# A change to a kernel

A Trainium2 kernel in raw Bass. Each change is traced through the code before it is run; then its result is given, and at the end why.

## The inputs

The reference program's inputs, by name, type and shape:

~~~text
L0_attn_query: float32 [2, 1024, 128]
L0_attn_Wq: float32 [128, 128]
L0_attn_Wk: float32 [128, 128]
L0_attn_Wv: float32 [128, 128]
L0_attn_Wo: float32 [128, 128]
L0_attn_lambda_q1: float32 [4]
L0_attn_lambda_k1: float32 [4]
L0_attn_lambda_q2: float32 [4]
L0_attn_lambda_k2: float32 [4]
L0_attn_subln_w: float32 [8]
L0_ffn_W1: float32 [512, 128]
L0_ffn_b1: float32 [512]
L0_ffn_W2: float32 [128, 512]
L0_ffn_b2: float32 [128]
L0_ffn_scale: float32 []
L0_c: float32 [2, 128]
L0_wmod: float32 [128, 768]
L1_attn_wq_w: float32 [128, 128]
L1_attn_wq_b: float32 [128]
L1_attn_wk_w: float32 [128, 128]
L1_attn_wk_b: float32 [128]
L1_attn_wv_w: float32 [128, 128]
L1_attn_wv_b: float32 [128]
L1_attn_wo_w: float32 [128, 128]
L1_attn_wo_b: float32 [128]
L1_ffn_W_r: float32 [128, 128]
L1_ffn_W_k: float32 [128, 128]
L1_ffn_W_v: float32 [128, 128]
L1_ffn_mu_r: float32 [128]
L1_ffn_mu_k: float32 [128]
L1_c: float32 [2, 128]
L1_wmod: float32 [128, 768]
L2_attn_w_kv_down: float32 [128, 128]
L2_attn_w_kv_up: float32 [128, 2048]
L2_attn_w_q: float32 [128, 1024]
L2_attn_w_out: float32 [1024, 128]
L2_ffn_router_w: float32 [64, 128]
L2_ffn_e_bias: float32 [64]
L2_ffn_gate_w: float32 [64, 128, 64]
L2_ffn_up_w: float32 [64, 128, 64]
L2_ffn_down_w: float32 [64, 64, 128]
L2_ffn_sh_gate_w: float32 [128, 256]
L2_ffn_sh_up_w: float32 [128, 256]
L2_ffn_sh_down_w: float32 [256, 128]
L2_c: float32 [2, 128]
L2_wmod: float32 [128, 768]
L3_attn_Wq: float32 [128, 128]
L3_attn_Wk: float32 [128, 128]
L3_attn_Wv: float32 [128, 128]
L3_attn_Wo: float32 [128, 128]
L3_attn_norm_const: float32 [1, 16, 1, 1]
L3_ffn_W1: float32 [512, 128]
L3_ffn_b1: float32 [512]
L3_ffn_W2: float32 [128, 512]
L3_ffn_b2: float32 [128]
L3_ffn_scale: float32 []
L3_c: float32 [2, 128]
L3_wmod: float32 [128, 768]
~~~

## The kernel

This version passes the check below. Parts that the changes do not touch are left out, as marked.

~~~python
import math
import numpy as np
import concourse.bass as bass
from concourse import mybir
from contextlib import ExitStack
F32 = mybir.dt.float32
BF16 = mybir.dt.bfloat16
ALU = mybir.AluOpType
ACT = mybir.ActivationFunctionType
X_AXIS = mybir.AxisListType.X
C = 128
B = 2
# ... lines 13 to 32 left out
    def __init__(self, sp=None, pool=None, pe=None, act=None, dve=None):
        self.sp, self.pool, self.pe, self.act, self.dve = sp, pool, pe, act, dve
# ... lines 35 to 61 left out
class NormSems:
    def __init__(self, nc):
        sem = lambda n: nc.alloc_semaphore("norm_" + n)
# ... lines 65 to 68 left out
class SetupSems:
    def __init__(self, nc):
        sem = lambda n: nc.alloc_semaphore("setup_" + n)
# ... lines 72 to 75 left out
        sb = lambda n, s, d=F32: nc.alloc_sbuf_tensor(n + "_res", s, d)
# ... lines 77 to 127 left out
        sb = lambda n, s: ctx.enter_context(nc.sbuf_tensor("mod_" + n, s, F32))
# ... lines 129 to 180 left out
    S = R.setup_sems
# ... lines 182 to 190 left out
        for sem, dst, src in loads:
            sp.dma_start(dst, src).then_inc(sem, 16)
    def late_sp(sp):
        for sem, dst, src in late_loads:
# ... lines 195 to 211 left out
    return Programs(sp=on_sp, pool=on_pool, act=on_act, dve=on_dve), Programs(sp=late_sp)
# ... lines 213 to 217 left out
        S = R.norm_sems
# ... lines 219 to 222 left out
        S.rows = self.n0
    def centre(self, pe, c):
        R, S = self.R, self.R.norm_sems
# ... lines 226 to 229 left out
        R, S = self.R, self.R.norm_sems
# ... lines 231 to 233 left out
        R, S = self.R, self.R.norm_sems
# ... lines 235 to 245 left out
        R, S = self.R, self.R.norm_sems
# ... lines 247 to 249 left out
        R, S = self.R, self.R.norm_sems
# ... lines 251 to 263 left out
        return Programs(sp=self.on_sp, pool=self.pool_program, act=self.on_act)
# ... lines 265 to 269 left out
    S = R.norm_sems
# ... lines 271 to 338 left out
def decay_programs(R, W):
# ... lines 340 to 347 left out
    def on_dve(dve):
# ... lines 349 to 351 left out
        dve.reciprocal(R.decay[:], R.decay[:]).then_inc(step, 1)
# ... lines 353 to 357 left out
def project_stage(nc, R, ctx, W, A, layer, join, modulation, last_chunk=None):
    pre = f"pj{layer}"
    bias = A.mask
    sb = lambda n, s, d=F32: ctx.enter_context(nc.sbuf_tensor(pre + n, s, d))
# ... lines 362 to 365 left out
    sem = lambda n: nc.alloc_semaphore(pre + n)
    scaled, qk, part1, rested, part2, part3, vp = (
        sem(n) for n in ("scaled", "qk", "part1", "rested", "part2", "part3", "vp"))
# ... lines 369 to 371 left out
    S, n0 = R.norm_sems, R.norm_sems.rows
# ... lines 373 to 565 left out
    return Programs(sp=on_sp, pool=on_pool, pe=on_pe, act=on_act, dve=on_dve)
def softmax_stage(nc, R, ctx, W, A):
# ... lines 568 to 571 left out
    sb = lambda n, s, d=F32: ctx.enter_context(nc.sbuf_tensor(pre + n, s, d))
    sem = lambda n: nc.alloc_semaphore(pre + n)
# ... lines 574 to 592 left out
    logged, inverted, divided, last_rec = (sem(n) for n in ("logged", "inverted", "divided", "last_rec"))
# ... lines 594 to 631 left out
    def on_sp(sp):
# ... lines 633 to 640 left out
        for n in range(2 * PAIRS - 1):
# ... lines 642 to 646 left out
            sp.wait_ge(inverted, n + 1)
# ... lines 648 to 806 left out
    def on_act(act):
# ... lines 808 to 815 left out
        def invert(n):
            act.wait_ge(logged, n + 1)
            act.activation(packed[:, n % 2, :], packed[:, n % 2, :], ACT.Exp, scale=-1.0).then_inc(inverted, 1)
# ... lines 819 to 892 left out
    return Programs(sp=on_sp, pool=on_pool, pe=on_pe, act=on_act, dve=on_dve)
# ... lines 894 to 916 left out
def diff_out_stage(nc, R, ctx, W, A, join):
    sb = lambda n, s, d=F32: ctx.enter_context(nc.sbuf_tensor("do_" + n, s, d))
    sem = lambda n: nc.alloc_semaphore("do_" + n)
# ... lines 920 to 922 left out
    picked, copied, squared, ms, deviated, inverted, spread, normed, proj, done = (
        sem(n) for n in ("picked", "copied", "squared", "ms", "dev", "inverted", "spread", "normed", "proj", "done"))
# ... lines 925 to 928 left out
    def on_pe(pe):
# ... lines 930 to 940 left out
        pe.wait_ge(inverted, 1)
# ... lines 942 to 955 left out
        pe.wait_ge(inverted, 2)
# ... lines 957 to 966 left out
    def on_act(act):
        def invert(i, rows):
# ... lines 969 to 971 left out
            act.activation(dev[rows, 1, :], dev[rows, 0, :], ACT.Exp, scale=-0.5).then_inc(inverted, 1)
# ... lines 973 to 1002 left out
def value_out_stage(nc, R, ctx, W, A, join):
    lift = ctx.enter_context(nc.sbuf_tensor("o1lift", [C, B], F32))
    proj, lifted, done = (nc.alloc_semaphore("o1" + n) for n in ("proj", "lifted", "done"))
# ... lines 1006 to 1051 left out
def out_stage(nc, R, ctx, W, layer, half, name, rhs, parts, w, ready, join):
    proj, done = (nc.alloc_semaphore(name + n) for n in ("proj", "done"))
# ... lines 1054 to 1081 left out
def lora_stage(nc, R, ctx, W, layer, rows, join):
    pre = f"ff{layer}"
    sb = lambda n, s, d=F32: ctx.enter_context(nc.sbuf_tensor(pre + n, s, d))
    sem = lambda n: nc.alloc_semaphore(pre + n)
# ... lines 1086 to 1093 left out
        sem(n) for n in ("turned", "copied", "spread", "outer", "eff", "up", "act", "down", "lifted", "done"))
# ... lines 1095 to 1097 left out
    S, n0 = R.norm_sems, rows.n0
# ... lines 1099 to 1215 left out
def mix_stage(nc, R, ctx, W, rows, join):
    sb = lambda n, s, d=F32: ctx.enter_context(nc.sbuf_tensor("mx_" + n, s, d))
    sem = lambda n: nc.alloc_semaphore("mx_" + n)
# ... lines 1219 to 1225 left out
        sem(n) for n in ("inv", "part", "mix", "prod", "sig", "relu", "sqd", "vprod", "step", "done"))
    join.ready = [(done, c + 1) for c in range(NC)]
    S, n0 = R.norm_sems, rows.n0
    def on_pe(pe):
        pe.wait_ge(W.loaded, W.count)
        for c in range(NC):
            if c < 2:
                pe.wait_ge(S.logged, n0 + 2 * c + 2)
            for i in range(2):
                pe.wait_ge(mix, 2 * c + i + 1)
                pe.matmul(R.ps[:, 2 * (c % 2) + i, :], w[:, i, :], mixed[:, i, c, :], start=True, stop=True)\
                  .then_inc(prod, 1)
            if c == 1:
                pe.wait_ge(sig, 2)
                pe.wait_ge(relu, 2)
        for c in range(NC):
            pe.wait_ge(sqd, c + 1)
            pe.matmul(R.ps[:, 4 + c, :], w[:, 2, :], k2[:, c, :], start=True, stop=True).then_inc(vprod, 1)
        for c in range(NC):
            join.norm.centre(pe, c)
            if c:
                join.norm.variance(pe, c - 1)
        join.norm.variance(pe, NC - 1)
    def on_act(act):
        for c in range(NC):
            act.wait_ge(prod, 2 * c + 1)
            act.activation(r[:, c, :], R.ps[:, 2 * (c % 2), :], ACT.Sigmoid).then_inc(sig, 1)
            act.wait_ge(prod, 2 * c + 2)
            act.activation(k[:, c, :], R.ps[:, 2 * (c % 2) + 1, :], ACT.Relu).then_inc(relu, 1)
    def on_dve(dve):
        dve.wait_ge(W.loaded, W.count)
        dve.tensor_scalar(mu[:, 2:4], mu[:, 0:2], -1.0, 1.0, ALU.mult, ALU.add).then_inc(inv, 1)
        dve.wait_ge(inv, 1)
        for c in range(NC):
            b, t = chunk(c)
            if c:
                rows.apply(dve, c)
            dve.wait_ge(S.out, n0 + c + 1)
            before = R.h[:, b, 3 + t.start:3 + t.stop]
            for i in range(2):
                dve.tensor_scalar(own[:, i, c, :], h_chunk(R, c), mu[:, i:i + 1], None, ALU.mult).then_inc(part, 1)
                dve.wait_ge(part, 2 * c + i + 1)
                dve.scalar_tensor_tensor(mixed[:, i, c, :], before, mu[:, 2 + i:3 + i], own[:, i, c, :],
                                         ALU.mult, ALU.add).then_inc(mix, 1)
        for c in range(NC):
            dve.wait_ge(relu, c + 1)
            dve.tensor_tensor(k2[:, c, :], k[:, c, :], k[:, c, :], ALU.mult).then_inc(sqd, 1)
        for c in range(NC):
            b, t = chunk(c)
            dve.wait_ge(vprod, c + 1)
            dve.wait_ge(sqd, c + 1)
            dve.scalar_tensor_tensor(k[:, c, :], R.ps[:, 4 + c, :], mod_cols(R, 1, 1, b)[2], r[:, c, :],
                                     ALU.mult, ALU.mult).then_inc(step, 1)
            dve.wait_ge(step, c + 1)
            dve.tensor_tensor(R.x[:, b, t], R.x[:, b, t], k[:, c, :], ALU.add).then_inc(done, 1)
        for c in range(NC):
            join.norm.apply(dve, c)
    return Programs(pe=on_pe, act=on_act, dve=on_dve)
def latent_stage(nc, R, W, lat):
    w = W.down
    prod, done = (nc.alloc_semaphore("lt_" + n) for n in ("prod", "done"))
    S, n0 = R.norm_sems, R.norm_sems.rows
    def on_pe(pe):
        pe.wait_ge(W.loaded, W.count)
        for c in range(NC):
            pe.wait_ge(S.out, n0 + c + 1)
            pe.matmul(R.ps[:, c, :], w[:], h_chunk(R, c), start=True, stop=True).then_inc(prod, 1)
    def on_act(act):
        for c in range(NC):
            b, t = chunk(c)
            act.wait_ge(prod, c + 1)
            act.activation(lat[:, b, t], R.ps[:, c, :], ACT.Copy).then_inc(done, 1)
    return Programs(pe=on_pe, act=on_act)
def causal_stage(nc, R, ctx, W, dram, lat, y):
    pre = "ca"
    sb = lambda n, s, d=F32: ctx.enter_context(nc.sbuf_tensor(pre + n, s, d))
    sem = lambda n: nc.alloc_semaphore(pre + n)
    w, late = W.qkv, R.xc[:].rearrange("p c t -> p (c t)")[:, 0:T]
    q, k = sb("q", [128, 2, B, T]), sb("k", [128, 2, B, T])
    v = sb("v", [128, 2, B, 8, C])
    p = [sb("p_short", [128, 2, CW]), sb("p_long", [128, 2, T])]
# ... lines 1307 to 1313 stand in the diff
    w_loaded = [sem("w_loaded0"), sem("w_loaded1")]
    s_full, max_done, exp_done = sem("s_full"), sem("max_done"), sem("exp_done")
    t_full, t_a, t_d = sem("t_full"), sem("t_a"), sem("t_d")
    pv_done, pv_out, inv_done, y_done = sem("pv_done"), sem("pv_out"), sem("inv_done"), sem("y_done")
    W.y_done = y_done
    STEPS = HEADS // 2
    PIECES = 12
    HALVES = (slice(0, PH), slice(PH, 2 * PH))
    PER_STEP = 8
    PER_BATCH = PER_STEP // B
    PAIRS = STEPS * PER_STEP
    def place(n):
        return n // PER_STEP, n % PER_STEP // PER_BATCH, n % PER_BATCH
    def row_tile(n, long):
        return 7 - place(n)[2] if long else place(n)[2]
    def ends_batch(n):
        return n % PER_BATCH == PER_BATCH - 1
    def turns(n, heads, long):
        return [("turn", n, long, heads, half) for half in range(2)]
    def short_turns(n):
        return turns(n, (0, 1), 0)
    def long_turns(n, hh):
        return turns(n, (hh,), 1)
    def pieces(n):
        hp, j = n // PER_STEP, n % PER_STEP
        if hp + 1 == STEPS or j >= PIECES // 2:
            return []
        return [(hp + 1, 2 * j + i) for i in range(2)]
    groups = [("project", 0, m) for m in range(PIECES)]
    groups += short_turns(0) + [("project", *x) for x in pieces(0)]
    for n in range(PAIRS):
        groups += long_turns(n, 0) + long_turns(n, 1)
        if n + 1 < PAIRS:
            groups += short_turns(n + 1) + [("project", *x) for x in pieces(n + 1)]
    number = {what: g for g, what in enumerate(groups)}
    def bank_of(what):
        return 4 + number[what] % 2
    def moved(g):
        return g // 2 + 1
    def scores_of(n, long):
        return 2 * (2 * n + long)
    def last_turn(n, long):
        return number[long_turns(n, 1)[-1] if long else short_turns(n)[-1]]
    def on_sp(sp):
        def load_weights(hp):
            sp.wait_ge(t_full, number["project", hp - 2, PIECES - 1] + 1)
            for i, n in enumerate(("q", "k", "v")):
                sp.dma_start(w[:, hp % 2, i, :], dram[f"L2_w{n}"][:, hp * C:(hp + 1) * C]).then_inc(w_loaded[hp % 2], 16)
# ... lines 1362 to 1370 stand in the diff
                sp.dma_start(rrow[PH * hh:PH * hh + PH, :].rearrange("p (t q) -> p t q", q=128),
                             r_dram[b:b + 1, hh::2, :].broadcast_to([PH, 8, 128])).then_inc(r_in, 16)
        sp.dma_start(late[:, T - 128:T], dram["late"]).then_inc(W.late_loaded, 16)
        load_weights(2)
        for hp in range(STEPS):
            for b in range(B):
                spread(hp * B + b)
            if hp + 3 < STEPS:
                load_weights(hp + 3)
    def on_pe(pe):
        def settled(g):
            pe.wait_ge(t_a, moved(g))
            if g % 2:
                pe.wait_ge(t_d, moved(g))
        def open_bank(what):
            g = number[what]
            if g >= 2:
                pe.wait_ge(t_d if g % 2 else t_a, moved(g - 2))
            return bank_of(what)
        def project(hp, m):
            if m == 0 and hp >= 2:
                pe.wait_ge(w_loaded[hp % 2], 48 * (hp // 2))
            bank = open_bank(("project", hp, m))
            if m < 8:
                b, t = chunk(m % 4)
                for cols in HALVES:
                    last = pe.matmul(R.ps[cols, bank, :], w[:, hp % 2, m // 4, cols], h_chunk(R, m) if m < 4 else lat[:, b, t],
                                     start=True, stop=True)
                last.then_inc(t_full, 1)
                return
            b, t = chunk(m - 8)
            for i in range(4):
                for cols in HALVES:
                    first = t.start + i * 128 + cols.start
                    last = pe.matmul(R.ps[cols, bank, i * C:(i + 1) * C], lat[:, b, first:first + PH],
                                     w[:, hp % 2, 2, :], start=True, stop=True)
            last.then_inc(t_full, 1)
        def score_part(n, long, c, bank, cols):
            hp, b, j = place(n)
            tb = row_tile(n, long)
            for hh in range(2):
                rows = HALVES[hh]
                last = pe.matmul(R.ps[:, 2 * hh + bank, 0:cols], q[rows, hp % 2, b, tb * 128:(tb + 1) * 128],
                                 k[rows, hp % 2, b, c * CW:c * CW + cols], start=True, stop=True)
                if not long or c:
                    last.then_inc(s_full, 1)
        def short_score(n):
            if n % PER_STEP == 0:
                settled(number["project", n // PER_STEP, 7])
            if n:
                pe.wait_ge(max_done, scores_of(n, 0))
            score_part(n, 0, 0, 1, (row_tile(n, 0) + 1) * 128)
        def long_score_first(n):
            score_part(n, 1, 0, 0, CW)
        def long_score_rest(n):
            pe.wait_ge(max_done, scores_of(n, 1))
            score_part(n, 1, 1, 1, (row_tile(n, 1) + 1) * 128 - CW)
        def turn(pair):
            _t, n, long, heads, _half = pair[0]
            banks = [open_bank(what) for what in pair]
            pe.wait_ge(exp_done, scores_of(n, long) + heads[-1] + 1)
            blocks = [(hh, s) for hh in heads for s in range(row_tile(n, long) + 1)]
            for i, (hh, s) in enumerate(blocks):
                for bank, rows in zip(banks, HALVES):
                    last = pe.transpose(R.ps[:, bank, i * PH:(i + 1) * PH], p[long][rows, hh, s * 128:(s + 1) * 128],
                                        R.ident[rows, rows])
                    if i + 1 == len(blocks):
                        last.then_inc(t_full, 1)
        def product(n, long):
            hp, b, j = place(n)
            tb = row_tile(n, long)
            settled(last_turn(n, long))
            if not long and n % PER_STEP == 0:
                settled(number["project", hp, PIECES - 1])
            if j == 0 and n >= PER_BATCH:
                pe.wait_ge(pv_out, 2 * (n // PER_BATCH) - 1 + long)
            for s in range(tb + 1):
                for hh in range(2):
                    last = pe.matmul(R.ps[PH * hh:PH * hh + PH, 6 + tb // 4, (tb % 4) * 128:(tb % 4 + 1) * 128],
                                     v[:, hp % 2, b, s, PH * hh:PH * hh + PH], pT[long][:, hh, s, :],
# ... lines 1451 to 1475 left out
                product(n + 1, 0)
    def projected(hp, m):
        if m < 8:
            b, t = chunk(m % 4)
            return (q if m < 4 else k)[:, hp % 2, b, t], PH ** -0.5 if m < 4 else 1.0
        b, t = chunk(m - 8)
        s = t.start // 128
        return v[:, hp % 2, b, s:s + 4, :].rearrange("p s c -> p (s c)"), 1.0
    def turned(what, src):
        _t, n, long, heads, half = what
        blocks = row_tile(n, long) + 1
        dst = pT[long][:, heads[0]:heads[-1] + 1, 0:blocks, HALVES[half]]
        return dst, src[:, 0:len(heads) * blocks * PH].rearrange("p (h s t) -> p h s t", h=len(heads), t=PH)
    def on_act(act):
        def move(what):
            bank = bank_of(what)
            act.wait_ge(t_full, number[what] + 1)
            if what[0] == "project":
                dst, scale = projected(*what[1:])
                act.activation(dst, R.ps[:, bank, :], ACT.Copy, scale=scale).then_inc(t_a, 1)
            else:
                act.activation(*turned(what, R.ps[:, bank, :]), ACT.Copy).then_inc(t_a, 1)
        def exponential(n, long, hh):
            _h, b, _j = place(n)
            tb = row_tile(n, long)
            a = scores_of(n, long) + hh
            act.wait_ge(max_done, a + 1)
            row = p[long][:, hh, 0:(tb + 1) * 128]
            act.activation(row, row, ACT.Exp, bias=nm[:, a % 4:a % 4 + 1], scale=-1.0, accum_out=rs[:, b, tb, hh:hh + 1]).then_inc(exp_done, 1)
        def take(n):
            hp, b, _j = place(n)
            act.wait_ge(pv_done, 2 * n + 2)
            for th in range(2):
                act.activation(y[:, hp, b, th * CW:(th + 1) * CW], R.ps[:, 6 + th, :], ACT.Copy).then_inc(pv_out, 1)
        for m in range(0, PIECES, 2):
            move(("project", 0, m))
        exponential(0, 0, 0)
        exponential(0, 0, 1)
        move(short_turns(0)[0])
        exponential(0, 1, 0)
        move(("project", *pieces(0)[0]))
        exponential(0, 1, 1)
        for n in range(PAIRS):
            move(long_turns(n, 0)[0])
            if n + 1 < PAIRS:
                exponential(n + 1, 0, 0)
                exponential(n + 1, 0, 1)
            move(long_turns(n, 1)[0])
            if n + 1 < PAIRS:
                move(short_turns(n + 1)[0])
                exponential(n + 1, 1, 0)
            if ends_batch(n):
                take(n)
            if n + 1 < PAIRS:
                exponential(n + 1, 1, 1)
                for x in pieces(n + 1)[0:1]:
                    move(("project", *x))
    def on_dve(dve):
        def move(what):
            bank = bank_of(what)
            dve.wait_ge(t_full, number[what] + 1)
            if what[0] == "project":
                dst, scale = projected(*what[1:])
                dve.tensor_scalar(dst, R.ps[:, bank, :], scale, None, ALU.mult).then_inc(t_d, 1)
            else:
                dve.tensor_copy(*turned(what, R.ps[:, bank, :])).then_inc(t_d, 1)
        def maximum(n, long, hh):
            tb = row_tile(n, long)
            a = scores_of(n, long) + hh
            dve.wait_ge(s_full, a + 1)
            if a >= 4:
                dve.wait_ge(exp_done, a - 3)
            cols = (tb + 1) * 128
            if long:
                src = R.ps[:, 2 * hh:2 * hh + 2, :].rearrange("p a c -> p (a c)")[:, 0:cols]
            else:
                src = R.ps[:, 2 * hh + 1, 0:cols]
            dve.tensor_tensor_reduce(p[long][:, hh, 0:cols], src, late[:, T - cols:T], -1.0, LARGEST,
                                     ALU.add, ALU.min, nm[:, a % 4:a % 4 + 1]).then_inc(max_done, 1)
        def invert(n):
# ... lines 1556 to 1563 stand in the diff
        maximum(0, 0, 0)
        maximum(0, 0, 1)
        maximum(0, 1, 0)
        move(short_turns(0)[1])
        maximum(0, 1, 1)
        move(("project", *pieces(0)[1]))
        for n in range(PAIRS):
            if n + 1 < PAIRS:
                maximum(n + 1, 0, 0)
            move(long_turns(n, 0)[1])
            if n + 1 < PAIRS:
                maximum(n + 1, 0, 1)
            move(long_turns(n, 1)[1])
            if ends_batch(n):
                invert(n)
            if n + 1 < PAIRS:
                maximum(n + 1, 1, 0)
                move(short_turns(n + 1)[1])
                maximum(n + 1, 1, 1)
                for x in pieces(n + 1)[1:2]:
                    move(("project", *x))
    def on_pool(pool):
        pool.memset(late[:, 0:T - 128], 0.0).then_inc(W.late_loaded, 1)
        for n in range(PER_BATCH - 1, PAIRS, PER_BATCH):
            hp, b, _j = place(n)
            pool.wait_ge(r_in, 32 * (n // PER_BATCH + 1))
            for th in range(2):
                pool.wait_ge(pv_out, 2 * (n // PER_BATCH) + th + 1)
                own = y[:, hp, b, th * CW:(th + 1) * CW]
                pool.tensor_tensor(own, own, rrow[:, th * CW:(th + 1) * CW], ALU.mult).then_inc(y_done, 1)
    return Programs(sp=on_sp, pool=on_pool, pe=on_pe, act=on_act, dve=on_dve)
def moe_stage(nc, R, ctx, W, dram, rows, join):
    sb = lambda n, s, d=F32: ctx.enter_context(nc.sbuf_tensor("ex_" + n, s, d))
    sem = lambda n: nc.alloc_semaphore("ex_" + n)
    w_dram = nc.dram_tensor("ex_w_dram", [E, N], F32, kind="Internal").ap()
    wT = sb("wT", [B * E, T])
    wb = sb("wb", [128, 2, N])
    rw, bias, before, shw = W.rw, W.bias, W.before, W.shw
    score = sb("score", [128, TB, E])
    sbias = sb("sbias", [128, TB, E])
    hi, lo = sb("hi", [128, TB * GRP, 4]), sb("lo", [128, TB * GRP, 4])
    t1, t2 = sb("t1", [128, TB * GRP, 4]), sb("t2", [128, TB * GRP, 4])
    grp = sb("grp", [128, TB, GRP])
    eq = sb("eq", [128, TB, GRP * GRP])
    rank = sb("rank", [128, TB, GRP])
    limit = sb("limit", [128, TB, GRP])
    paired = sb("paired", [128, TB // B, B, E])
    masked = sb("masked", [128, TB, E])
    left = sb("left", [128, TB, E])
    top = sb("top", [128, TB, 8])
    tot = sb("tot", [128, TB])
    prod, scored, routed, top_step, weighed, turned, out_a, out_d = (
        sem(n) for n in ("prod", "scored", "step", "top", "weighed", "turned", "out_a", "out_d"))
    w_stored = [sem("w_stored0"), sem("w_stored1")]
    shs, shu, shh = sb("shs", [C, 2, CW]), sb("shu", [C, 2, CW]), sb("shh", [C, 2, CW])
    sh_g, sh_u, sh_silu, sh_copied, sh_hid, sh_down = (
        sem("sh_" + n) for n in ("g", "u", "silu", "copied", "hid", "down"))
    SH = 2 * NC
    SH_FIRST = 7
    wg, wu, wd = W.wg, W.wu, W.wd
    s = sb("s", [C, 2, CW])
    su = sb("su", [C, 2, CW])
    hid = sb("hid", [C, 4, CW])
    ld = [sem("ld0"), sem("ld1")]
    w_ld = [sem("w_ld0"), sem("w_ld1")]
    w_first = [sem("w_first0"), sem("w_first1")]
    g_full, silu_done, u_full, su_done, hid_done, d_done, res_done = (
        sem(n) for n in ("g_full", "silu", "u_full", "su", "hid", "d", "res"))
    G_BANK, U_BANK = 4, 5
    STEPS = EP // 2
    join.ready = [(res_done, c + 1) for c in range(NC)]
    def on_sp(sp):
        def load(pair, slot):
            sp.dma_start(wg[:, slot, :], dram["ex_gate"][bass.ds(pair * C, C), :]).then_inc(ld[slot], 16)
            sp.dma_start(wu[:, slot, :], dram["ex_up"][bass.ds(pair * C, C), :]).then_inc(ld[slot], 16)
            sp.dma_start(wd[:, slot, :], dram["ex_down"][bass.ds(pair * C, C), :]).then_inc(ld[slot], 16)
        def load_routed(pair, slot):
            for e in range(2):
                sp.dma_start(wb[e * EH:(e + 1) * EH, slot, :],
                             w_dram[bass.ds(pair * 2 + e, 1), :].broadcast_to([EH, N])).then_inc(w_ld[slot], 16)
# ... lines 1644 to 1669 left out
    S, n0 = R.norm_sems, rows.n0
# ... lines 1671 to 1765 left out
    def on_dve(dve):
# ... lines 1767 to 1826 left out
        after(dve.reciprocal(tot[:], tot[:]))
# ... lines 1828 to 1863 left out
    return Programs(sp=on_sp, pool=on_pool, pe=on_pe, act=on_act, dve=on_dve)
def linear_stage(nc, R, ctx, W, attn):
    sb = lambda n, s, d=F32: ctx.enter_context(nc.sbuf_tensor("la_" + n, s, d))
    sem = lambda n: nc.alloc_semaphore("la_" + n)
# ... lines 1868 to 1876 left out
        sem(n) for n in ("kvp", "v_copied", "k_copied", "k_squared", "k_sum", "k_floor", "k_root", "k_inverted", "k_hat", "outer",
                         "masked", "att", "done"))
    S, n0 = R.norm_sems, R.norm_sems.rows
# ... lines 1880 to 2020 left out
    return Programs(sp=on_sp)
# ... lines 2022 to 2126 left out
        W.before = W.add("before", [128, GRP * GRP], dram["before"].broadcast_to([128, GRP * GRP]))
# ... lines 2128 to 2235 left out
~~~

## The check

Each version is built for the chip and then run in the instruction-level simulator with its race detector on. The run must end, and the outputs must be finite and agree with the reference within bounds. A version can fail by a data race, a semaphore race, a deadlock, NaN or inf, wrong values, a read of memory that it has not written, or a refusal by the build. The simulator fills memory that was never written with NaN and refuses most reads of bytes that still belong to an earlier tile.

## Change 1, to the kernel above

~~~diff
--- before.py
+++ after.py
@@ -1307,7 +1307,8 @@
     pT = [sb("pT_short", [128, 2, 4, 128]), sb("pT_long", [128, 2, 8, 128])]
     nm = sb("nm", [128, 4])
     rs = sb("rs", [128, B, 8, 2])
-    rinv = sb("rinv", [128, B, 8, 2])
+    rinv = sb("rinv", [128, B, 32])
+    rturn = sb("rturn", [128, B, 32])
     rrow = sb("rrow", [128, T])
     r_dram = nc.dram_tensor(pre + "r_dram", [B, 16, 128], F32, kind="Internal").ap()
     r_out, r_in = sem("r_out"), sem("r_in")
@@ -1362,9 +1363,9 @@
         def spread(m):
             b = m % B
             sp.wait_ge(inv_done, m + 1)
-            sp.dma_start(r_dram[b].rearrange("a q -> q a"), rinv[:, b].rearrange("p t h -> p (t h)"),
-                         allow_slow_non_contiguous=True).then_inc(r_out, 16)
-            sp.wait_ge(r_out, 16 * (m + 1))
+            for i in range(4):
+                sp.dma_start(r_dram[b][:, 32 * i:32 * i + 32], rturn[32 * i:32 * i + 16, b]).then_inc(r_out, 16)
+            sp.wait_ge(r_out, 64 * (m + 1))
             if m:
                 sp.wait_ge(y_done, 2 * m)
             for hh in range(2):
@@ -1556,8 +1557,10 @@
             b = place(n)[1]
             dve.wait_ge(exp_done, scores_of(n, 1) + 2)
             if n >= 2 * PER_BATCH:
-                dve.wait_ge(r_out, 16 * (n // PER_BATCH - 1))
-            dve.reciprocal(rinv[:, b], rs[:, b]).then_inc(inv_done, 1)
+                dve.wait_ge(r_out, 64 * (n // PER_BATCH - 1))
+            dve.reciprocal(rinv[:, b, 0:16], rs[:, b].rearrange("p t h -> p (t h)"))
+            dve.transpose(rturn[:, b], rinv[:, b]).then_inc(inv_done, 1)
+        dve.memset(rinv[:], 1.0)
         dve.wait_ge(W.late_loaded, 17)
         for m in range(1, PIECES, 2):
             move(("project", 0, m))
~~~

### Trace

1. The diff, in order.
- Hunk 1: `rinv` goes from `[128, B, 8, 2]` to `[128, B, 32]`; a new SBUF buffer `rturn` `[128, B, 32]` is added.
- Hunk 2: in `spread`, one strided store of `rinv` into `r_dram[b]` becomes four stores of `rturn[32 * i:32 * i + 16, b]`; the `r_out` wait goes from 16 to 64 per trip.
- Hunk 3: in `invert`, the `r_out` threshold goes to 64, `reciprocal` writes columns 0:16 and loses its increment, and `dve.transpose` into `rturn` carries `inv_done`. An unsignalled `dve.memset(rinv[:], 1.0)` opens the Vector program.

2. Space. The old `rinv` took 2·16·4 = 128 bytes per partition. The new one takes 2·32·4 = 256, and `rturn` another 256. Growth is 384 bytes per partition. The total cannot be formed from the printed lines, but this growth is small.

3. Does the index map hold? `rs[:, b]` is `[128, 8, 2]`, flattened to 16 columns a = 2·t + h, matching `rinv[:, b, 0:16]` at `[128, 16]`. The Trainium skill's VectorE page says that the Vector transpose works on independent 32×32 blocks, so `rturn[32i + a, b, q] = rinv[32i + q, b, a]`. The rows 32i to 32i+15 therefore hold a = 0..15 for queries 32i..32i+31. Store i = 0 writes `r_dram[b][:, 0:32]` from partitions 0..15, and store i = 3 writes columns 96:128 from partitions 96..111. Both sides are `[16, 32]`. The old layout `[a, q]` is reproduced. The readers `r_dram[b:b + 1, hh::2, :]` still get 8 rows t for head hh. Values agree.

4. Are the transpose operands legal and fully written? Source and destination are both `[128, 32]` F32 in SBUF, dimensions divisible by 32, starting on partition 0. Columns 16:32 of each `rinv[:, b]` are written by the opening memset under that name, and columns 0:16 by the reciprocal. Rows 16..31 of each `rturn` quadrant receive the 1.0 padding and are never stored. No unwritten byte reaches DRAM.

5. The semaphore counts. `r_out` now gains 4·16 = 64 per `spread`. For m = 0 the wait is 64, for m = 1 it is 128, and for m = 2 it is 192. `sp` waits out all four stores before the loads and before the next `spread`, so stores of two trips never overlap on `r_out`. The full 64 cannot be reached with any of the four unfinished, since each gives at most 16. `inv_done` still rises once per `invert`, so `sp.wait_ge(inv_done, m + 1)` matches. `r_in` stays at 32 per trip and `on_pool` waits for 32·(m + 1), unchanged.

6. Reuse of `rturn[:, b]`. PER_BATCH is 4. `invert` runs at n = 3, 7, 11, and so on, which are m = 0, 1, 2. At n = 11 the test `n >= 8` holds and the wait is 64·(2 − 1) = 64, which means that the stores of m = 0, same b = 0, are finished. At n = 15 it is 128, covering m = 1. At m = 0 and 1 each slot is fresh. The same wait sits before both Vector instructions. `sp` issued those stores after `inv_done`, so the old transpose's read of `rinv[:, b]` is also over before the new reciprocal writes it. This reuse closes.

7. Can the cycle through `sp` deadlock? The Vector wait at m asks for stores of m − 2, which need `inv_done` of m − 2 and, through `sp` order, the end of earlier spreads, which depend on `y_done` of earlier products. None of these depends on the Vector work of m. No new cycle appears.

8. The two adjacent Vector instructions in `invert`:
`dve.reciprocal(rinv[:, b, 0:16], ...)`
`dve.transpose(rturn[:, b], rinv[:, b]).then_inc(inv_done, 1)`
At n = 3, b = 0: the reciprocal writes columns 0:16 of `rinv[:, 0]` on all 128 partitions, and the next Vector instruction reads columns 0:32 of it. Does anything make the transpose start after those writes land? The reciprocal has no `then_inc`, and no `wait_ge` stands between the two lines. Queue order only starts them in order. The Trainium skill's VectorE page states that the DRAIN does not make a same-engine read-after-write safe, and reports stale reads on trn2 between consecutive Vector instructions without a semaphore. The earlier waits on `exp_done` and `r_out` precede both instructions, so neither lies between them. The kernel's own dependent pairs do otherwise: in `mix_stage`, `own` is written with `.then_inc(part, 1)` followed by `dve.wait_ge(part, 2 * c + i + 1)` before the read. Here nothing orders the write before the read. It repeats at n = 7, 11 and to the last batch.

9. The memset. `dve.memset(rinv[:], 1.0)` has no increment either, and the reciprocal of m = 0 overwrites columns 0:16 while the transpose reads 16:32. Between them stand the maxima, moves and waits on other engines that themselves depend on later Vector increments such as `max_done`. Whether the detector counts such a chain as ordering the memset's completion is not shown. This is a possible second unordered pair, weaker than step 8.

10. Weighing. Layout, counts, slot reuse and legality close. The reciprocal-to-transpose dependency on `rinv[:, b, 0:16]` is unordered on every schedule and is met at the first `invert`, n = 3. A stale read could also leave wrong values, because the memset's 1.0 is what lies underneath, but the race detector should meet the unordered pair first. The forecast is a data race on `rinv`.

Verdict before the run: it fails with a data race (chance of passing: 5 in 100).

### Result

The version failed with a data race.

~~~text
RaceCondition: Single-core race (core 0)
READ(carinv) without proper synchronization with prior op WRITE(carinv) which is DVE instruction #1108, but this READ is only synchronized with DVE instructions through #1104.
Prior Instruction I-24984 : DVE Reciprocal wait:S[caexp_done]>=16 out=[dt.float32@carinv_set:[[64, 128], [1, 16]]] in=[dt.float32@cars_set:[[32, 128], [1, 16]]] 
Current Instruction I-24985 : DVE StreamTranspose out=[dt.float32@carturn_set:[[64, 128], [1, 32]]] in=[dt.float32@carinv_set:[[64, 128], [1, 32]]]  update:S[cainv_done]++1
~~~

## Trying a fix

Step 8 found it. The prior WRITE(carinv), DVE #1108, is the Reciprocal; the StreamTranspose is the READ, synchronised only through #1104. Letting the Reciprocal also raise `inv_done`, with a Vector wait between the two, supplies the order; `spread` must then count two increments per batch.

~~~diff
--- before.py
+++ after.py
@@ -1363,5 +1363,5 @@
         def spread(m):
             b = m % B
-            sp.wait_ge(inv_done, m + 1)
+            sp.wait_ge(inv_done, 2 * (m + 1))
             for i in range(4):
                 sp.dma_start(r_dram[b][:, 32 * i:32 * i + 32], rturn[32 * i:32 * i + 16, b]).then_inc(r_out, 16)
@@ -1559,5 +1559,6 @@
             if n >= 2 * PER_BATCH:
                 dve.wait_ge(r_out, 64 * (n // PER_BATCH - 1))
-            dve.reciprocal(rinv[:, b, 0:16], rs[:, b].rearrange("p t h -> p (t h)"))
+            dve.reciprocal(rinv[:, b, 0:16], rs[:, b].rearrange("p t h -> p (t h)")).then_inc(inv_done, 1)
+            dve.wait_ge(inv_done, 2 * (n // PER_BATCH) + 1)
             dve.transpose(rturn[:, b], rinv[:, b]).then_inc(inv_done, 1)
         dve.memset(rinv[:], 1.0)
~~~

The transpose of batch m now starts only after `inv_done` reaches 2m + 1, which its own reciprocal supplies; `sp` waits for 2m + 2, so it still stores finished transposes. No semaphore or space is added. The next reciprocal's increment must be ordered after the transpose that `sp` counts; later Vector waits likely do that, as before. The opening memset lies earlier than #1104 in program order. The remaining risk is a fault in the transpose or stores, not yet run. Chance of passing: 88 in 100.

The patched version passed the check.

The pass confirms that the wait orders the pair and that the doubled `inv_done` count suits `sp`; the patched version was not run on a chip. It cures the fault and gives up no part of the change: only dependent instructions are held apart. The forecast's "must" is too strict: the next reciprocal's increment would also be safe if it were ordered after the wait in `sp`. The printed lines do order it after the transpose: the next `invert` waits for an `exp_done` count whose last exponential waits for the `max_done` of a maximum that stands after that transpose in the Vector program.

## Why change 1 failed

The Trainium skill's VectorE page gives the rule: the DRAIN does not make a same-engine read-after-write safe, and a semaphore between the two instructions does. In the passing kernel one `reciprocal` carried `inv_done` itself and `sp` waited on it; no second Vector instruction read `rinv`.

The values on a chip could be wrong too. The page measured stale reads on trn2 without a semaphore, though not for this exact pair; a stale read here would return leftover `rinv` values.

The trace in hindsight. Step 8 decided it and holds.

Step 9's open doubt about the memset is settled for the failing run. The memset opens the Vector program, and six project moves, four maxima and more stand between it and the first `invert`, so it lies well before the last instruction through which the read was synchronized. The patched version leaves it unsignalled and passes, so it still rests on that chain. Steps 3 to 6 on layout, `r_out` counts and slot reuse agree with the pass, which keeps those lines. Step 10's possible stale 1.0 was not seen, because the check stopped at the race.

To carry over. When one Vector instruction is split into two and the increment moves to the second, check that a wait before the second covers the completion of the first. The increment may be the first's own, as in the patch, or that of a later compute instruction on the same engine, as for the memset.
